# A change to a kernel

A Trainium2 kernel in Tile for eight cores. Each change is traced through the code before it is run; then its result is given, and at the end why.

## The inputs

From the reference program:

~~~python
kernel_name = 'mk_xattn_ffn_d1_seqx_r4_4e5ba6'
~~~

The reference program's inputs, by name, type and shape, before any split over the cores:

~~~text
x: bfloat16 [8, 112, 256]
ctx_768: bfloat16 [8, 375, 192]
L0_xattn_Wq: bfloat16 [256, 256]
L0_xattn_bq: bfloat16 [256]
L0_xattn_Wk: bfloat16 [192, 256]
L0_xattn_bk: bfloat16 [256]
L0_xattn_Wv: bfloat16 [192, 256]
L0_xattn_bv: bfloat16 [256]
L0_xattn_Wo: bfloat16 [256, 256]
L0_xattn_bo: bfloat16 [256]
L0_ffn_W_exp: bfloat16 [256, 1024]
L0_ffn_b_exp: bfloat16 [1024]
L0_ffn_up_weights: bfloat16 [10, 512, 2, 2]
L0_ffn_up_bias: bfloat16 [1024]
L0_ffn_down_weights: bfloat16 [10, 512, 2, 2]
L0_ffn_W_con: bfloat16 [1024, 256]
L0_ffn_b_con: bfloat16 [256]
L0_ffn_down_bias: bfloat16 [256]
~~~

## The kernel

This version passes the check below.

~~~python
import numpy as np
import ml_dtypes
import concourse.bass as bass
from concourse import masks, mybir
BF = mybir.dt.bfloat16
F32 = mybir.dt.float32
ALU = mybir.AluOpType
ACTF = mybir.ActivationFunctionType
T, D, S, CK, H, DH = 112, 256, 375, 192, 16, 16
KP, NCH = 125, 3
I32 = mybir.dt.int32
ET = mybir.EngineType
LENG = [ET.PE, ET.Activation, ET.DVE]
ENGS = {ET.PE, ET.Activation, ET.DVE, ET.Pool, ET.SP}
ALLC = ("core_a", "core_b", "hbm")
def input_shard_spec():
    return {
        "x": (ALLC, None, None),
        "ctx_768": (ALLC, None, None),
        "L0_ffn_W_exp": (None, ALLC),
        "L0_ffn_b_exp": (ALLC,),
        "L0_ffn_up_bias": (ALLC,),
    }
def _block_consts():
    c = np.zeros((128, 7 * 128 + 127), np.float32)
    b, r = np.arange(128)[:, None] // 64, np.arange(128)[:, None] % 64
    i = np.arange(128)[None, :]
    for s in range(7):
        c[:, 128 * s : 128 * s + 128] = ((i >> (s + 1)) == (r >> s)) & (((i >> s) & 1) == b)
        n = 1 << s
        c[:, 896 + n - 1 : 896 + 2 * n - 1] = (r % n) == np.arange(n)[None, :]
    return c.astype(ml_dtypes.bfloat16)
def _sel_consts():
    c = np.zeros((8, 24, 4, 28), np.float32)
    for core in range(8):
        k0, k1, k2 = core & 1, (core >> 1) & 1, core >> 2
        for i0 in range(2):
            c[core, 8 + 2 * k1 + k0, 2 * k2 + i0, i0] = 1
            c[core, 12 + 2 * k2 + k1, 2 * i0 + k0, 14 + i0] = 1
            for i1 in range(2):
                c[core, 4 + 2 * i0 + k0, 2 * k1 + i1, 2 + 2 * i1 + i0] = 1
                c[core, 12 + 4 + 2 * k2 + i0, 2 * i1 + k1, 14 + 2 + 2 * i1 + i0] = 1
                for i2 in range(2):
                    c[core, 2 * i0 + i1, 2 * k0 + i2, 6 + 4 * i2 + 2 * i1 + i0] = 1
                    c[core, 12 + 8 + 2 * i1 + i0, 2 * i2 + k2, 14 + 6 + 4 * i2 + 2 * i1 + i0] = 1
    return c.reshape(8 * 24, 112).astype(ml_dtypes.bfloat16)
SAFE = 72.0
PIECES = ((0, 48), (48, 80), (80, 112))
QUARTER = float(0x3E800000)
def kernel(tc, ins, outs):
    nc = tc.nc
    out = outs[0]
    V, A, G, PE, SP = nc.vector, nc.scalar, nc.gpsimd, nc.tensor, nc.sync
    consts = _block_consts()
    ctab = nc.inline_tensor(np.ascontiguousarray(consts[:, 0:896]), name="ctab")
    dtab = nc.inline_tensor(np.ascontiguousarray(consts[:, 896:]), name="dtab")
    stab = nc.inline_tensor(_sel_consts(), name="stab")
    with (
        tc.sbuf_pool(name="sb", bufs=1) as sb,
        tc.psum_pool(name="ps", bufs=2) as psS,
        tc.psum_pool(name="po", bufs=1) as psO,
        tc.psum_pool(name="pm", bufs=2) as psM,
        tc.psum_pool(name="pf", bufs=1) as psF,
    ):
        def pm(shape, dt=F32):
            return psM.tile(shape, dt, name="pm")
        def pf(shape, dt=F32):
            return psF.tile(shape, dt, name="pf")
        def psc_tile(p=128):
            return psS.tile([p, 2, 512], F32, name="psc")
        def st(shape, dt, name):
            return sb.tile(shape, dt, name=name)
        x_sb = st([T, D], BF, "x_sb")
        ctx_sb = st([KP, NCH, CK], BF, "ctx_sb")
        cst = st([128, 896], BF, "cst")
        dlt = st([128, 127], BF, "dlt")
        sel = st([24, 112], BF, "sel")
        wq = st([128, 2, D], BF, "wq")
        wk = st([96, 2, D], BF, "wk")
        wv = st([96, 2, D], BF, "wv")
        wo = st([128, 2, D], BF, "wo")
        bcol = [st([128, 2], BF, f"bcol{i}") for i in range(2)]
        b32 = [st([128, 2], F32, f"b32{i}") for i in range(2)]
        bvb = st([KP, D], BF, "bvb")
        bxb = st([T, 2, D], BF, "bxb")
        bor = st([1, D], BF, "bor")
        bcd = st([T, D], F32, "bcd")
        x1c = st([T, D], F32, "x1c")
        wex = st([128, 2, 128], BF, "wex")
        wexT = st([128, 257], BF, "wexT")
        wco = st([128, 8, D], BF, "wco")
        upb = st([128, 1], BF, "upb")
        upf = st([128, 1], F32, "upf")
        ubc = st([128, 1], F32, "ubc")
        ubj = st([128, 8], F32, "ubj")
        callr = st([128, 8], F32, "callr")
        w789r = st([24, 512], BF, "w789r")
        wrow = st([14, 256], BF, "wrow")
        idt = st([128, 128], BF, "idt")
        hmask = st([128, 4], BF, "hmask")
        vaug = st([KP, NCH, H, 17], BF, "vaug")
        zer = st([128, 512], BF, "zer")
        dummy = st([1, 2], F32, "dummy")
        epst = st([T, 1], F32, "epst")
        hm8 = st([128, 8], BF, "hm8")
        absb = st([128, 2], BF, "absb")
        kmax = [st([128, 1], F32, f"kmax{i}") for i in range(2)]
        qmax = [st([128, 1], BF, f"qmax{i}") for i in range(2)]
        hk = [st([128, 8], BF, f"hk{i}") for i in range(2)]
        bmax = [st([KP, 1], F32, f"bmax{i}") for i in range(2)]
        shf = st([KP, 1], F32, "shf")
        scl = st([1, 2], I32, "scl")
        sreg = [A.alloc_register(f"sreg{i}") for i in range(2)]
        ones1 = st([1, T], BF, "ones1")
        flag = st([1, 1], I32, "flag")
        ident = idt[:]
        ws = (ins["L0_ffn_up_weights"], ins["L0_ffn_down_weights"])
        g_s = st([128, 257], BF, "g_s")
        g_r = st([128, 8, 257], BF, "g_r")
        u_s = st([128, 257], BF, "u_s")
        u_r = st([128, 8, 257], BF, "u_r")
        d_s = st([128, D], BF, "d_s")
        d_r = st([128, 8, D], BF, "d_r")
        y_s = st([T, D], BF, "y_s")
        y_r = st([T, 8, D], BF, "y_r")
        kT = [st([128, KP * NCH], BF, f"kT{i}") for i in range(2)]
        qb = st([128, 2, 4, T], BF, "qb")
        ctxT = st([96, 2, KP * NCH], BF, "ctxT")
        xnT = st([128, 2, T], BF, "xnT")
        attn = st([T, H, DH], BF, "attn")
        rden = st([T, H], F32, "rden")
        attnT = st([128, 2, T], BF, "attnT")
        xn2T = st([128, 2, T], BF, "xn2T")
        gT = st([128, 8, T], BF, "gT")
        def col(i):
            return ins[i].rearrange("(k p) -> p k", k=2)
        def lnorm(src, name, after_stats=None):
            sta = st([T, 6], F32, name + "st")
            mv = st([T, 2], F32, name + "mv")
            sd = st([T, 1], F32, name + "sd")
            rs = st([T, 1], F32, name + "rs")
            o = st([T, D], BF, name + "o")
            V.bn_stats(out=sta[:], in_=src)
            V.bn_aggr(out=mv[:], in_=sta[:])
            A.activation(sd[:], mv[:, 1:2], ACTF.Sqrt, bias=epst[:])
            if after_stats:
                after_stats()
            V.reciprocal(rs[:], sd[:])
            V.tensor_scalar(out=o[:], in0=src, scalar1=mv[:, 0:1], scalar2=rs[:], op0=ALU.subtract, op1=ALU.mult)
            return o
        cctx = tc.collective(
            replica_groups=[list(range(8))],
            shared_outs=[g_r[:], u_r[:], d_r[:], y_r[:]],
            sems=3 + len(PIECES),
        )
        with tc.manual_schedule(engines=ENGS), cctx as cc:
            def rowb(n, p):
                return ins[n].rearrange("(o n) -> o n", o=1).to_broadcast([p, D])
            A.dma_start(out=x_sb[:], in_=ins["x"][0])
            SP.dma_start(out=ctx_sb[:], in_=ins["ctx_768"][0].rearrange("(p c) d -> p c d", c=NCH))
            A.dma_start(out=wk[:], in_=ins["L0_xattn_Wk"].rearrange("(k p) n -> p k n", k=2))
            A.dma_start(out=wq[:], in_=ins["L0_xattn_Wq"].rearrange("(k p) n -> p k n", k=2))
            masks.make_identity(nc, idt[:])
            G.dma_start(out=bcol[1][:], in_=col("L0_xattn_bk"))
            G.dma_start(out=bcol[0][:], in_=col("L0_xattn_bq"))
            G.memset(ones1[:], 1.0)
            pid = SP.partition_id()
            for m in range(2):
                SP.dma_start(out=wrow[7 * m : 7 * m + 7, :], in_=ws[m][0:7, bass.ds(pid * 64, 64)].rearrange("s r a b -> s (r a b)"))
            SP.dma_start(out=dlt[:], in_=dtab[:, :])
            SP.dma_start(out=cst[:], in_=ctab[:, :])
            SP.dma_start(out=wv[:], in_=ins["L0_xattn_Wv"].rearrange("(k p) n -> p k n", k=2))
            for m in range(2):
                SP.dma_start(out=w789r[12 * m : 12 * m + 12, :], in_=ws[m][7:10].rearrange("s (q p) a b -> (s q) (p a b)", q=4))
            SP.dma_start(out=sel[:], in_=stab[bass.ds(pid * 24, 24), :])
            SP.dma_start(out=bvb[:], in_=rowb("L0_xattn_bv", KP))
            SP.dma_start(out=wex[:], in_=ins["L0_ffn_W_exp"].rearrange("(k p) n -> p k n", k=2))
            SP.dma_start(out=wexT[:, 256:257], in_=ins["L0_ffn_b_exp"].rearrange("(p o) -> p o", o=1))
            SP.dma_start(out=wco[:], in_=ins["L0_ffn_W_con"].rearrange("(g p) c -> p g c", g=8))
            SP.dma_start(out=wo[:], in_=ins["L0_xattn_Wo"].rearrange("(k p) n -> p k n", k=2))
            SP.dma_start(out=bor[:], in_=ins["L0_xattn_bo"].rearrange("(o n) -> o n", o=1))
            SP.dma_start(out=upb[:], in_=ins["L0_ffn_up_bias"].rearrange("(p o) -> p o", o=1))
            for i, n in enumerate(("L0_ffn_b_con", "L0_ffn_down_bias")):
                SP.dma_start(out=bxb[:, i], in_=rowb(n, T))
            V.memset(zer[:], 0.0)
            V.memset(dummy[:], 1.0)
            V.memset(epst[:], 1e-5)
            def fill(n, out):
                for i in range(4 * n):
                    PE.matmul(out[:, 128 * (i % 4) : 128 * (i % 4) + 128], zer[:, 0 : out.shape[0]], zer[:, 0:128], start=True, stop=True)
            A.activation(dummy[:, 1:2], dummy[:, 0:1], ACTF.Sqrt)
            V.tensor_reduce(out=hmask[:], in_=idt[:].rearrange("p (s h e) -> p h s e", s=2, h=4), axis=mybir.AxisListType.XY, op=ALU.max)
            V.memset(vaug[:, :, :, 16:17], 1.0)
            V.tensor_reduce(out=hm8[:], in_=idt[:].rearrange("p (h e) -> p h e", e=16), axis=mybir.AxisListType.X, op=ALU.max)
            V.tensor_single_scalar(out=hm8[:], in_=hm8[:], scalar=-0.25, op=ALU.mult)
            def ctx_t():
                pcs = [pm([96, NCH, 128], BF), pf([96, NCH, 128], BF)]
                for k in range(2):
                    for c in range(NCH):
                        PE.transpose(pcs[k][:, c, 0:KP], ctx_sb[:, c, 96 * k : 96 * k + 96], ident[:KP, :KP])
                ctv = ctxT[:].rearrange("p k (c n) -> p k c n", c=NCH)
                return ctv, pcs
            def kproj(g, pk, k):
                PE.matmul(pk, wk[:, k, 128 * g : 128 * g + 128], ctxT[:, k], start=(k == 0), stop=(k == 1))
            def kevac(g, pk):
                V.tensor_scalar(out=kT[g][:], in0=pk, scalar1=b32[1][:, g : g + 1], scalar2=None, op0=ALU.add)
            def qproj(g, pq):
                for k in range(2):
                    PE.matmul(pq[:], wq[:, k, 128 * g : 128 * g + 128], xnT[:, k], start=(k == 0), stop=(k == 1))
            def qevac(g, pq):
                V.scalar_tensor_tensor(
                    out=qb[:, g],
                    in0=pq[:].unsqueeze(1).to_broadcast([128, 4, T]),
                    scalar=b32[0][:, g : g + 1],
                    in1=hmask[:].unsqueeze(2).to_broadcast([128, 4, T]),
                    op0=ALU.add,
                    op1=ALU.mult,
                )
            def kbound(i):
                V.tensor_reduce(out=kmax[i][:], in_=kT[i][:], axis=mybir.AxisListType.X, op=ALU.max, apply_absolute_value=True)
            def khead(i):
                V.tensor_scalar(out=hk[i][:], in0=hm8[:], scalar1=kmax[i][:], scalar2=None, op0=ALU.mult)
            def qbound(g, pq):
                V.tensor_reduce(out=qmax[g][:], in_=pq[:], axis=mybir.AxisListType.X, op=ALU.max, apply_absolute_value=True)
            def bound(g, pb):
                PE.matmul(pb, qmax[g][:].to_broadcast([128, KP]), hk[g][:], start=True, stop=False)
                PE.matmul(pb, absb[:, g : g + 1].to_broadcast([128, KP]), hk[g][:], start=False, stop=True)
            def shift(i, pb):
                V.tensor_reduce(out=bmax[i][:], in_=pb, axis=mybir.AxisListType.X, op=ALU.min)
                if i == 0:
                    V.tensor_scalar(out=shf[:], in0=bmax[i][:], scalar1=SAFE, scalar2=0.0, op0=ALU.add, op1=ALU.min)
                V.tensor_scalar(out=scl[:, i : i + 1], in0=bmax[i][0:1, :], scalar1=-SAFE, scalar2=QUARTER, op0=ALU.is_ge, op1=ALU.mult)
            def vproj(c, pv):
                for k in range(2):
                    PE.matmul(pv, ctxT[:, k, KP * c : KP * c + KP], wv[:, k], start=(k == 0), stop=(k == 1))
            def vevac(c, pv):
                V.tensor_tensor(
                    out=vaug[:, c, :, 0:16],
                    in0=pv.rearrange("p (h d) -> p h d", h=H),
                    in1=bvb[:].rearrange("p (h d) -> p h d", h=H),
                    op=ALU.add,
                )
            pe, ps = {}, {}
            def scores(g, c):
                psc = psc_tile(KP)
                for q in range(2):
                    PE.matmul(
                        psc[:, q, 0:448],
                        kT[g][64 * q : 64 * q + 64, KP * c : KP * c + KP],
                        qb[64 * q : 64 * q + 64, g],
                        start=True,
                        stop=True,
                    )
                ps[g, c] = psc
            def exps(g, c):
                psc = ps[g, c]
                pexp = st([KP, 8, T], BF, f"pexp{g}{c}")
                src, dst = psc[:, :, 0:448], pexp[:].rearrange("p (q h) t -> p q (h t)", q=2)
                if g == 0 and c == 0:
                    A.activation(dst, src, ACTF.Exp, bias=shf[:], scale=0.25)
                else:
                    A.activation(dst, src, ACTF.Exp, scale=sreg[g])
                pe[g, c] = pexp
            def pvmm(g, c, po):
                for h in range(8):
                    PE.matmul(po[:, 8 * g + h], pe[g, c][:, h], vaug[:, c, 8 * g + h], start=(g == 0 and c == 0 and h == 0), stop=(g == 1 and c == 2 and h == 7))
            def norm(po):
                V.reciprocal(rden[:], po[:, :, 16])
                V.tensor_tensor(out=attn[:], in0=po[:, :, 0:16], in1=rden[:].unsqueeze(2).to_broadcast([T, H, 16]), op=ALU.mult)
                pa = pm([128, 2, T], BF)
                for g in range(2):
                    PE.transpose(pa[:, g], attn[:, 8 * g : 8 * g + 8].rearrange("p h d -> p (h d)"), ident[:T, :T])
                V.tensor_copy(attnT[:], pa[:])
            wsel = st([128, 2, 2, 7], BF, "wsel")
            wexp = st([128, 508], BF, "wexp")
            c78 = st([128, 2, 2, 2], F32, "c78")
            call = st([128, 2, 2, 4], F32, "call")
            c7s = st([128, 2, 14], F32, "c7s")
            dc = st([128, 2, 8, 128], BF, "dc")
            ta = st([128, 2, 64], F32, "ta")
            tb = st([128, 2, 64], F32, "tb")
            mfull = st([128, 2, 128], BF, "mfull")
            mdT = st([128, 128], BF, "mdT")
            xs = st([128, 256], BF, "xs")
            def pick():
                pw = pf([128, 2, 14])
                for a in range(2):
                    for b in range(2):
                        PE.matmul(
                            pw[64 * b : 64 * b + 64, a],
                            wrow[:].rearrange("s (r e) -> s r e", e=4)[:, :, 2 * a + b],
                            idt[0:14, 0:14],
                            start=(a == 0),
                            stop=(a == 1),
                        )
                V.tensor_copy(wsel[:].rearrange("p a m s -> p a (m s)"), pw[:])
            def expand():
                for s in range(7):
                    n = 1 << s
                    G.tensor_tensor(
                        out=wexp[:, 4 * n - 4 : 8 * n - 4].rearrange("p (m a q) -> p m a q", m=2, a=2),
                        in0=wsel[:, :, :, s].rearrange("p a m -> p m a").unsqueeze(3).to_broadcast([128, 2, 2, n]),
                        in1=dlt[:, n - 1 : 2 * n - 1].unsqueeze(1).unsqueeze(1).to_broadcast([128, 2, 2, n]),
                        op=ALU.mult,
                    )
            def compose(mid, between):
                pfs = pf([128, 508])
                for s in range(7):
                    n = 1 << s
                    seg = slice(4 * n - 4, 8 * n - 4)
                    PE.matmul(pfs[:, seg], cst[:, 128 * s : 128 * s + 128], wexp[:, seg], start=(s == 0), stop=(s == 6))
                mid()
                V.tensor_copy(ta[:, :, 0:2], pfs[:, 0:4].rearrange("p (m a) -> p m a", m=2))
                cur, nxt = ta, tb
                between = dict(between)
                for s in range(1, 7):
                    if s in between:
                        between[s]()
                    n = 1 << s
                    dst = mfull if s == 6 else nxt
                    V.tensor_tensor(
                        out=dst[:, :, 0 : 2 * n].rearrange("p m (a q) -> p m a q", a=2),
                        in0=cur[:, :, 0:n].unsqueeze(2).to_broadcast([128, 2, 2, n]),
                        in1=pfs[:, 4 * n - 4 : 8 * n - 4].rearrange("p (m a q) -> p m a q", m=2, a=2),
                        op=ALU.mult,
                    )
                    cur, nxt = nxt, cur
            def cross_mm():
                pcs = pf([128, 28])
                for e in range(4):
                    PE.matmul(pcs[:], w789r[:].rearrange("r (p e) -> r p e", e=4)[:, :, e], sel[:, 28 * e : 28 * e + 28], start=(e == 0), stop=(e == 3))
                return pcs
            def cross_evac(pcs):
                V.tensor_copy(c7s[:], pcs[:].rearrange("p (m v) -> p m v", m=2))
            def cross():
                G.tensor_tensor(
                    out=c78[:],
                    in0=c7s[:, :, 2:6].rearrange("p m (a g) -> p m a g", a=2),
                    in1=c7s[:, :, 0:2].unsqueeze(2).to_broadcast([128, 2, 2, 2]),
                    op=ALU.mult,
                )
                G.tensor_tensor(
                    out=call[:],
                    in0=c7s[:, :, 6:14].rearrange("p m (a g) -> p m a g", a=2),
                    in1=c78[:].rearrange("p m a g -> p m (a g)").unsqueeze(2).to_broadcast([128, 2, 2, 4]),
                    op=ALU.mult,
                )
            def diags_v():
                for g in range(8):
                    V.tensor_scalar(out=dc[:, 0, g], in0=ident, scalar1=call[:].rearrange("p m a g -> p m (a g)")[:, 0, g : g + 1], scalar2=None, op0=ALU.mult)
            def diags():
                G.tensor_tensor(
                    out=dc[:, 1],
                    in0=ident.unsqueeze(1).to_broadcast([128, 8, 128]),
                    in1=call[:].rearrange("p m a g -> p m (a g)")[:, 1].unsqueeze(2).to_broadcast([128, 8, 128]),
                    op=ALU.mult,
                )
            def wex_t0():
                pw = pm([128, 2, 128], BF)
                for k in range(2):
                    PE.transpose(pw[:, k], wex[:, k], ident)
                return pw
            def wex_t1(pw):
                V.tensor_copy(wexT[:, 0:256].rearrange("p (k n) -> p k n", k=2), pw[:])
            def gmap():
                pg = pf([128, 257])
                PE.matmul(pg[:], mfull[:, 0], wexT[:], start=True, stop=True)
                V.tensor_copy(g_s[:], pg[:])
            def ei(b):
                return 4 * (b & 1) + 2 * ((b >> 1) & 1) + (b >> 2)
            def pofill(n, start=False):
                for _ in range(n):
                    PE.matmul(po[:, 272:512], zer[:, 0:T], zer[:, 0:240], start=start, stop=start)
            psc0, psc1 = psc_tile(), psc_tile()
            fill(5, psc0[:, 0])
            ctv, pcs = ctx_t()
            fill(1, psc0[:, 1])
            G.tensor_copy(b32[1][:], bcol[1][:])
            G.tensor_copy(b32[0][:], bcol[0][:])
            xn = lnorm(x_sb[:], "ln1", lambda: V.tensor_copy(ctv[:, 0], pcs[0][:, :, 0:KP]))
            A.copy(ctv[:, 1], pcs[1][:, :, 0:KP])
            pk = pm([128, KP * NCH])
            px = pm([128, 2, T], BF)
            kproj(0, pk[:], 0)
            kproj(0, pk[:], 1)
            A.activation(kT[0][:], pk[:], ACTF.Identity, bias=b32[1][:, 0:1])
            A.activation(absb[:], b32[0][:], ACTF.Abs)
            A.activation(dummy[:, 1:2], kT[0][0:1, 0:1], ACTF.Exp)
            for k in range(2):
                PE.transpose(px[:, k], xn[:, 128 * k : 128 * k + 128], ident[:T, :T])
            V.tensor_copy(xnT[:], px[:])
            pick()
            expand()
            kbound(0)
            pk1 = psc1[:, 0, 0 : KP * NCH]
            pq = [pm([128, T]), pm([128, T])]
            fill(1, psc0[:, 1])
            qproj(0, pq[0])
            qbound(0, pq[0])
            khead(0)
            qevac(0, pq[0])
            kproj(1, pk1, 0)
            kproj(1, pk1, 1)
            A.activation(kT[1][:], pk1, ACTF.Identity, bias=b32[1][:, 1:2])
            qproj(1, pq[1])
            qs1 = st([128, T], BF, "qs1")
            A.activation(qs1[:], pq[1][:], ACTF.Identity, bias=b32[0][:, 1:2])
            fill(1, psc0[:, 1])
            pv = [None] * 3
            pb = psO.tile([KP, 512], F32, name="po")
            pv[0] = pb[:, 256:512]
            vproj(0, pv[0])
            bound(0, pb[:, 0:8])
            px7 = cross_mm()
            shift(0, pb[:, 0:8])
            scores(0, 0)
            exps(0, 0)
            A.reg_load(sreg[0], scl[:, 0:1])
            scores(0, 1)
            exps(0, 1)
            cross_evac(px7)
            G.tensor_tensor(out=qb[:, 1], in0=qs1[:].unsqueeze(1).to_broadcast([128, 4, T]), in1=hmask[:].unsqueeze(2).to_broadcast([128, 4, T]), op=ALU.mult)
            pv[1] = pm([KP, D])
            vproj(1, pv[1][:])
            kbound(1)
            qbound(1, qs1)
            khead(1)
            vevac(0, pv[0])
            cross()
            diags()
            po = psO.tile([T, 512], F32, name="po")
            pov = po[:, 0:272].rearrange("p (h e) -> p h e", h=H)
            pb2 = pm([KP, 8])
            bound(1, pb2[:])
            shift(1, pb2[:])
            V.tensor_scalar(out=flag[:], in0=bmax[0][0:1, :], scalar1=bmax[1][0:1, :], scalar2=-SAFE, op0=ALU.min, op1=ALU.is_lt)
            vevac(1, pv[1][:])
            pwx = []
            def mid():
                scores(0, 2)
                exps(0, 2)
                A.reg_load(sreg[1], scl[:, 1:2])
                pv[2] = pm([KP, D])
                vproj(2, pv[2][:])
                scores(1, 0)
                exps(1, 0)
                pvmm(0, 0, pov)
            def mid3():
                scores(1, 1)
                exps(1, 1)
                pwx.append(wex_t0())
                scores(1, 2)
                exps(1, 2)
            def mid6():
                wex_t1(pwx[0])
                vevac(2, pv[2][:])
            compose(mid, {3: mid3})
            mid6()
            gmap()
            n = cc.remote_dma_broadcast_einops(g_r[:], g_s[:], remote_sem=cc.sems[0], repeat="R p f -> S p R f")
            pvmm(0, 1, pov)
            diags_v()
            G.tensor_copy(upf[:], upb[:])
            G.tensor_copy(
                callr[:].rearrange("p (z y x) -> p z y x", z=2, y=2),
                call[:].rearrange("p m a g -> p m (a g)")[:, 0].rearrange("p (x y z) -> p z y x", x=2, y=2),
            )
            G.tensor_tensor(out=bcd[:], in0=bxb[:, 0], in1=bxb[:, 1], op=ALU.add)
            A.activation(dummy[:, 1:2], pe[1, 2][0:1, 0, 0:1], ACTF.Sqrt)
            pvmm(0, 2, pov)
            pvmm(1, 0, pov)
            pvmm(1, 1, pov)
            pmt = pf([128, 128], BF)
            PE.transpose(pmt[:], mfull[:, 1], ident)
            V.tensor_copy(mdT[:], pmt[:])
            unsafe = nc.values_load(flag[0:1, 0:1], engines=LENG, min_val=0, max_val=1)
            pvmm(1, 2, pov)
            V.reciprocal(rden[:], pov[:, :, 16])
            V.tensor_tensor(out=attn[:], in0=pov[:, :, 0:16], in1=rden[:].unsqueeze(2).to_broadcast([T, H, 16]), op=ALU.mult)
            px1 = pm([T, D])
            PE.matmul(px1[:], ident[:T, :T], x_sb[:], start=True, stop=False)
            PE.matmul(px1[:], ones1[:], bor[:], start=False, stop=False)
            with tc.If(unsafe > 0):
                sc = st([T, S], F32, "sc")
                mx = st([T, 1], F32, "mx")
                pr = st([T, S], BF, "pr")
                prT = st([KP, NCH, T], BF, "prT")
                rd1 = st([T, 1], F32, "rd1")
                A.activation(dummy[:, 1:2], epst[0:1, :], ACTF.Exp)
                for g in range(2):
                    for q in range(2):
                        for h in range(4):
                            hd = 8 * g + 4 * q + h
                            ps1 = pf([T, S])
                            PE.matmul(ps1[:], qb[64 * q : 64 * q + 64, g, h], kT[g][64 * q : 64 * q + 64], start=True, stop=True)
                            V.tensor_scalar(out=sc[:], in0=ps1[:], scalar1=0.25, scalar2=1e4, op0=ALU.mult, op1=ALU.min)
                            V.tensor_single_scalar(out=sc[:], in_=sc[:], scalar=-1e4, op=ALU.max)
                            V.tensor_reduce(out=mx[:], in_=sc[:], axis=mybir.AxisListType.X, op=ALU.max)
                            V.tensor_scalar(out=sc[:], in0=sc[:], scalar1=mx[:], scalar2=None, op0=ALU.subtract)
                            A.activation(pr[:], sc[:], ACTF.Exp)
                            pt1 = pf([KP, NCH, 128], BF)
                            for c in range(NCH):
                                PE.transpose(pt1[:, c, 0:T], pr[:, KP * c : KP * c + KP], ident[:T, :T])
                            V.tensor_copy(prT[:], pt1[:, :, 0:T])
                            po1 = psO.tile([T, 17], F32, name="po")
                            for c in range(NCH):
                                PE.matmul(po1[:], prT[:, c], vaug[:, c, hd], start=(c == 0), stop=(c == 2))
                            V.reciprocal(rd1[:], po1[:, 16:17])
                            V.tensor_scalar(out=attn[:, hd], in0=po1[:, 0:16], scalar1=rd1[:], scalar2=None, op0=ALU.mult)
                A.activation(dummy[:, 1:2], epst[0:1, :], ACTF.Sqrt)
            cc.wait_inc(cc.sems[0], n, acquire=[g_r[:]])
            pus = psc_tile()
            def usum(k):
                for r in range(8):
                    PE.matmul(pus[:, 0, 128 * k : 128 * k + 128], g_r[:, r, 128 * k : 128 * k + 128], dc[:, 0, ei(r)], start=(r == 0 and k == 0), stop=(r == 7 and k == 1))
            usum(0)
            pa = pm([128, 2, T], BF)
            for g in range(2):
                PE.transpose(pa[:, g], attn[:, 8 * g : 8 * g + 8].rearrange("p h d -> p (h d)"), ident[:T, :T])
            V.tensor_copy(attnT[:], pa[:])
            V.tensor_tensor_reduce(
                out=ubj[:],
                in0=g_r[:, :, 256],
                in1=callr[:],
                scale=1.0,
                scalar=upf[:],
                op0=ALU.mult,
                op1=ALU.add,
                accum_out=ubc[:],
            )
            usum(1)
            for q in range(2):
                PE.matmul(px1[:], attnT[:, q], wo[:, q], start=False, stop=(q == 1))
            V.tensor_copy(u_s[:, 256:257], ubc[:])
            A.copy(u_s[:, 0:256], pus[:, 0, 0:256])
            n1 = cc.remote_dma_broadcast_einops(u_r[:], u_s[:], remote_sem=cc.sems[1], repeat="R p f -> S p R f")
            pX = pf([128, 256])
            for g in range(8):
                PE.matmul(pX[:], dc[:, 1, g], wco[:, g], start=(g == 0), stop=(g == 7))
            xn2 = lnorm(px1[:], "ln2")
            A.copy(xs[:], pX[:])
            pd = pf([128, 256])
            PE.matmul(pd[:], mdT[:], xs[:], start=True, stop=True)
            A.copy(d_s[:], pd[:])
            n3 = cc.remote_dma_broadcast_einops(d_r[:], d_s[:], remote_sem=cc.sems[2], repeat="R p f -> S p R f")
            A.activation(dummy[:, 1:2], epst[0:1, :], ACTF.Gelu)
            px2 = pm([128, 2, T], BF)
            for k in range(2):
                PE.transpose(px2[:, k], xn2[:, 128 * k : 128 * k + 128], ident[:T, :T])
            V.tensor_copy(xn2T[:], px2[:])
            V.tensor_tensor(out=x1c[:], in0=px1[:], in1=bcd[:], op=ALU.add)
            cc.wait_inc(cc.sems[1], n1, acquire=[u_r[:]])
            cc.wait_inc(cc.sems[2], n3, acquire=[d_r[:]])
            phs = [psc_tile(), psc_tile()]
            for hh in range(2):
                PE.matmul(phs[hh][:, 0, 0:448], ident, u_r[:, 4 * hh : 4 * hh + 4, 256:257].to_broadcast([128, 4, T]), start=True, stop=False)
            py = psO.tile([T, 512], F32, name="po")
            for hh in range(2):
                for g in range(4):
                    for k in range(2):
                        PE.matmul(phs[hh][:, 0, T * g : T * g + T], u_r[:, 4 * hh + g, 128 * k : 128 * k + 128], xn2T[:, k], start=False, stop=(g == 3 and k == 1))
                A.activation(gT[:, 4 * hh : 4 * hh + 4].rearrange("p g t -> p (g t)"), phs[hh][:, 0, 0:448], ACTF.Gelu)
            py = py[:, 0:D]
            for g in range(8):
                PE.matmul(py, gT[:, g], d_r[:, g], start=(g == 0), stop=(g == 7))
            V.tensor_tensor(out=y_s[:], in0=py, in1=x1c[:], op=ALU.add)
            ns = [cc.remote_dma_broadcast_einops(y_r[a:b], y_s[a:b], remote_sem=cc.sems[3 + i], repeat="R p f -> S p R f") for i, (a, b) in enumerate(PIECES)]
            for i, (a, b) in enumerate(PIECES):
                cc.wait_inc(cc.sems[3 + i], ns[i], acquire=[y_r[a:b]])
                (SP, A, SP)[i].dma_start(out=out[:, a:b].rearrange("r p f -> p r f"), in_=y_r[a:b])
~~~

## The check

Each version is built for the chip and then run in the instruction-level simulator with its race detector on. The run must end, and the outputs must be finite and agree with the reference within bounds. A version can fail by a data race, a semaphore race, a deadlock, NaN or inf, wrong values, a read of memory that it has not written, or a refusal by the build. The simulator fills memory that was never written with NaN and refuses most reads of bytes that still belong to an earlier tile. Tile gives a tile its slot at its first write; tiles of one tag take their slots in the order in which the code first writes them, while other ready work may be reordered; a deadlock over slots is found when the kernel is built. The race detector takes semaphore waits and drains, with what follows from them, as order. Queue order serves between TensorE's matmuls and transposes, except in the row-tile case below; on another engine it does not order a compute instruction's write after an earlier compute instruction's read, whatever the distance. It also counts as data races, when nothing orders them, two engines on one PSUM bank and 32-partition quadrant, reads included; two matmuls from different row tiles of one tiling mode into one bank and quadrant; and two Pool instructions in which different Q7 cores both read or both write the same 16 partitions, the cores being counted from each operand's start partition. A wait on an engine's compute instruction covers its earlier compute instructions. Most reads of SBUF or PSUM bytes last written under another tensor's name are refused, padding included.

## Change 1, to the kernel above

~~~diff
--- before.py
+++ after.py
@@ -70,7 +70,7 @@
             return psS.tile([p, 2, 512], F32, name="psc")
         def st(shape, dt, name):
             return sb.tile(shape, dt, name=name)
-        x_sb = st([T, D], BF, "x_sb")
+        x_sb = st([T + 1, D], BF, "x_sb")
         ctx_sb = st([KP, NCH, CK], BF, "ctx_sb")
         cst = st([128, 896], BF, "cst")
         dlt = st([128, 127], BF, "dlt")
@@ -83,7 +83,6 @@
         b32 = [st([128, 2], F32, f"b32{i}") for i in range(2)]
         bvb = st([KP, D], BF, "bvb")
         bxb = st([T, 2, D], BF, "bxb")
-        bor = st([1, D], BF, "bor")
         bcd = st([T, D], F32, "bcd")
         x1c = st([T, D], F32, "x1c")
         wex = st([128, 2, 128], BF, "wex")
@@ -102,7 +101,10 @@
         zer = st([128, 512], BF, "zer")
         dummy = st([1, 2], F32, "dummy")
         epst = st([T, 1], F32, "epst")
+        neghalf = st([T, 1], F32, "neghalf")
         hm8 = st([128, 8], BF, "hm8")
+        hmf = st([128, 4], F32, "hmf")
+        hmb = st([128, 4], F32, "hmb")
         absb = st([128, 2], BF, "absb")
         kmax = [st([128, 1], F32, f"kmax{i}") for i in range(2)]
         qmax = [st([128, 1], BF, f"qmax{i}") for i in range(2)]
@@ -111,7 +113,7 @@
         shf = st([KP, 1], F32, "shf")
         scl = st([1, 2], I32, "scl")
         sreg = [A.alloc_register(f"sreg{i}") for i in range(2)]
-        ones1 = st([1, T], BF, "ones1")
+        idb = st([T + 1, T], BF, "idb")
         flag = st([1, 1], I32, "flag")
         ident = idt[:]
         ws = (ins["L0_ffn_up_weights"], ins["L0_ffn_down_weights"])
@@ -137,15 +139,14 @@
         def lnorm(src, name, after_stats=None):
             sta = st([T, 6], F32, name + "st")
             mv = st([T, 2], F32, name + "mv")
-            sd = st([T, 1], F32, name + "sd")
             rs = st([T, 1], F32, name + "rs")
             o = st([T, D], BF, name + "o")
             V.bn_stats(out=sta[:], in_=src)
             V.bn_aggr(out=mv[:], in_=sta[:])
-            A.activation(sd[:], mv[:, 1:2], ACTF.Sqrt, bias=epst[:])
+            G.tensor_single_scalar(out=rs[:], in_=mv[:, 1:2], scalar=1e-5, op=ALU.add)
+            G.tensor_tensor(out=rs[:], in0=rs[:], in1=neghalf[:], op=ALU.pow)
             if after_stats:
                 after_stats()
-            V.reciprocal(rs[:], sd[:])
             V.tensor_scalar(out=o[:], in0=src, scalar1=mv[:, 0:1], scalar2=rs[:], op0=ALU.subtract, op1=ALU.mult)
             return o
         cctx = tc.collective(
@@ -156,14 +157,15 @@
         with tc.manual_schedule(engines=ENGS), cctx as cc:
             def rowb(n, p):
                 return ins[n].rearrange("(o n) -> o n", o=1).to_broadcast([p, D])
-            A.dma_start(out=x_sb[:], in_=ins["x"][0])
+            A.dma_start(out=x_sb[0:T], in_=ins["x"][0])
             SP.dma_start(out=ctx_sb[:], in_=ins["ctx_768"][0].rearrange("(p c) d -> p c d", c=NCH))
             A.dma_start(out=wk[:], in_=ins["L0_xattn_Wk"].rearrange("(k p) n -> p k n", k=2))
             A.dma_start(out=wq[:], in_=ins["L0_xattn_Wq"].rearrange("(k p) n -> p k n", k=2))
             masks.make_identity(nc, idt[:])
             G.dma_start(out=bcol[1][:], in_=col("L0_xattn_bk"))
             G.dma_start(out=bcol[0][:], in_=col("L0_xattn_bq"))
-            G.memset(ones1[:], 1.0)
+            G.memset(idb[96 : T + 1], 1.0)
+            G.tensor_copy(idb[0:T], ident[0:T, 0:T])
             pid = SP.partition_id()
             for m in range(2):
                 SP.dma_start(out=wrow[7 * m : 7 * m + 7, :], in_=ws[m][0:7, bass.ds(pid * 64, 64)].rearrange("s r a b -> s (r a b)"))
@@ -178,17 +180,18 @@
             SP.dma_start(out=wexT[:, 256:257], in_=ins["L0_ffn_b_exp"].rearrange("(p o) -> p o", o=1))
             SP.dma_start(out=wco[:], in_=ins["L0_ffn_W_con"].rearrange("(g p) c -> p g c", g=8))
             SP.dma_start(out=wo[:], in_=ins["L0_xattn_Wo"].rearrange("(k p) n -> p k n", k=2))
-            SP.dma_start(out=bor[:], in_=ins["L0_xattn_bo"].rearrange("(o n) -> o n", o=1))
+            SP.dma_start(out=x_sb[T : T + 1], in_=ins["L0_xattn_bo"].rearrange("(o n) -> o n", o=1))
             SP.dma_start(out=upb[:], in_=ins["L0_ffn_up_bias"].rearrange("(p o) -> p o", o=1))
             for i, n in enumerate(("L0_ffn_b_con", "L0_ffn_down_bias")):
                 SP.dma_start(out=bxb[:, i], in_=rowb(n, T))
             V.memset(zer[:], 0.0)
             V.memset(dummy[:], 1.0)
             V.memset(epst[:], 1e-5)
+            V.memset(neghalf[:], -0.5)
             def fill(n, out):
                 for i in range(4 * n):
                     PE.matmul(out[:, 128 * (i % 4) : 128 * (i % 4) + 128], zer[:, 0 : out.shape[0]], zer[:, 0:128], start=True, stop=True)
-            A.activation(dummy[:, 1:2], dummy[:, 0:1], ACTF.Sqrt)
+            A.activation(dummy[:, 1:2], dummy[:, 0:1], ACTF.Exp)
             V.tensor_reduce(out=hmask[:], in_=idt[:].rearrange("p (s h e) -> p h s e", s=2, h=4), axis=mybir.AxisListType.XY, op=ALU.max)
             V.memset(vaug[:, :, :, 16:17], 1.0)
             V.tensor_reduce(out=hm8[:], in_=idt[:].rearrange("p (h e) -> p h e", e=16), axis=mybir.AxisListType.X, op=ALU.max)
@@ -208,11 +211,13 @@
                 for k in range(2):
                     PE.matmul(pq[:], wq[:, k, 128 * g : 128 * g + 128], xnT[:, k], start=(k == 0), stop=(k == 1))
             def qevac(g, pq):
+                for h in range(2, 4):
+                    A.activation(qb[:, g, h], pq[:], ACTF.Identity, bias=hmb[:, h : h + 1], scale=hmf[:, h : h + 1])
                 V.scalar_tensor_tensor(
-                    out=qb[:, g],
-                    in0=pq[:].unsqueeze(1).to_broadcast([128, 4, T]),
+                    out=qb[:, g, 0:2],
+                    in0=pq[:].unsqueeze(1).to_broadcast([128, 2, T]),
                     scalar=b32[0][:, g : g + 1],
-                    in1=hmask[:].unsqueeze(2).to_broadcast([128, 4, T]),
+                    in1=hmask[:, 0:2].unsqueeze(2).to_broadcast([128, 2, T]),
                     op0=ALU.add,
                     op1=ALU.mult,
                 )
@@ -377,15 +382,16 @@
             fill(1, psc0[:, 1])
             G.tensor_copy(b32[1][:], bcol[1][:])
             G.tensor_copy(b32[0][:], bcol[0][:])
-            xn = lnorm(x_sb[:], "ln1", lambda: V.tensor_copy(ctv[:, 0], pcs[0][:, :, 0:KP]))
+            G.tensor_copy(hmf[:], hmask[:])
+            G.tensor_scalar(out=hmb[:], in0=hmask[:], scalar1=b32[0][:, 0:1], scalar2=None, op0=ALU.mult)
+            xn = lnorm(x_sb[0:T], "ln1", lambda: V.tensor_copy(ctv[:, 0], pcs[0][:, :, 0:KP]))
             A.copy(ctv[:, 1], pcs[1][:, :, 0:KP])
             pk = pm([128, KP * NCH])
             px = pm([128, 2, T], BF)
             kproj(0, pk[:], 0)
             kproj(0, pk[:], 1)
             A.activation(kT[0][:], pk[:], ACTF.Identity, bias=b32[1][:, 0:1])
-            A.activation(absb[:], b32[0][:], ACTF.Abs)
-            A.activation(dummy[:, 1:2], kT[0][0:1, 0:1], ACTF.Exp)
+            V.scalar_tensor_tensor(out=absb[:], in0=b32[0][:], scalar=-1.0, in1=b32[0][:], op0=ALU.mult, op1=ALU.max)
             for k in range(2):
                 PE.transpose(px[:, k], xn[:, 128 * k : 128 * k + 128], ident[:T, :T])
             V.tensor_copy(xnT[:], px[:])
@@ -466,7 +472,7 @@
                 call[:].rearrange("p m a g -> p m (a g)")[:, 0].rearrange("p (x y z) -> p z y x", x=2, y=2),
             )
             G.tensor_tensor(out=bcd[:], in0=bxb[:, 0], in1=bxb[:, 1], op=ALU.add)
-            A.activation(dummy[:, 1:2], pe[1, 2][0:1, 0, 0:1], ACTF.Sqrt)
+            A.activation(dummy[:, 1:2], pe[1, 2][0:1, 0, 0:1], ACTF.Gelu)
             pvmm(0, 2, pov)
             pvmm(1, 0, pov)
             pvmm(1, 1, pov)
@@ -478,8 +484,12 @@
             V.reciprocal(rden[:], pov[:, :, 16])
             V.tensor_tensor(out=attn[:], in0=pov[:, :, 0:16], in1=rden[:].unsqueeze(2).to_broadcast([T, H, 16]), op=ALU.mult)
             px1 = pm([T, D])
-            PE.matmul(px1[:], ident[:T, :T], x_sb[:], start=True, stop=False)
-            PE.matmul(px1[:], ones1[:], bor[:], start=False, stop=False)
+            PE.matmul(px1[:], idb[:], x_sb[:], start=True, stop=False)
+            pX = pf([128, 256])
+            def xmm(lo, hi):
+                for g in range(lo, hi):
+                    PE.matmul(pX[:], dc[:, 1, g], wco[:, g], start=(g == 0), stop=(g == 7))
+            xmm(0, 3)
             with tc.If(unsafe > 0):
                 sc = st([T, S], F32, "sc")
                 mx = st([T, 1], F32, "mx")
@@ -491,14 +501,14 @@
                     for q in range(2):
                         for h in range(4):
                             hd = 8 * g + 4 * q + h
-                            ps1 = pf([T, S])
-                            PE.matmul(ps1[:], qb[64 * q : 64 * q + 64, g, h], kT[g][64 * q : 64 * q + 64], start=True, stop=True)
-                            V.tensor_scalar(out=sc[:], in0=ps1[:], scalar1=0.25, scalar2=1e4, op0=ALU.mult, op1=ALU.min)
+                            ps1 = psS.tile([T, 2, 512], F32, name="psc")[:, 0, 0:S]
+                            PE.matmul(ps1, qb[64 * q : 64 * q + 64, g, h], kT[g][64 * q : 64 * q + 64], start=True, stop=True)
+                            V.tensor_scalar(out=sc[:], in0=ps1, scalar1=0.25, scalar2=1e4, op0=ALU.mult, op1=ALU.min)
                             V.tensor_single_scalar(out=sc[:], in_=sc[:], scalar=-1e4, op=ALU.max)
                             V.tensor_reduce(out=mx[:], in_=sc[:], axis=mybir.AxisListType.X, op=ALU.max)
                             V.tensor_scalar(out=sc[:], in0=sc[:], scalar1=mx[:], scalar2=None, op0=ALU.subtract)
                             A.activation(pr[:], sc[:], ACTF.Exp)
-                            pt1 = pf([KP, NCH, 128], BF)
+                            pt1 = psS.tile([KP, NCH, 128], BF, name="psc")
                             for c in range(NCH):
                                 PE.transpose(pt1[:, c, 0:T], pr[:, KP * c : KP * c + KP], ident[:T, :T])
                             V.tensor_copy(prT[:], pt1[:, :, 0:T])
@@ -507,7 +517,7 @@
                                 PE.matmul(po1[:], prT[:, c], vaug[:, c, hd], start=(c == 0), stop=(c == 2))
                             V.reciprocal(rd1[:], po1[:, 16:17])
                             V.tensor_scalar(out=attn[:, hd], in0=po1[:, 0:16], scalar1=rd1[:], scalar2=None, op0=ALU.mult)
-                A.activation(dummy[:, 1:2], epst[0:1, :], ACTF.Sqrt)
+                A.activation(dummy[:, 1:2], epst[0:1, :], ACTF.Gelu)
             cc.wait_inc(cc.sems[0], n, acquire=[g_r[:]])
             pus = psc_tile()
             def usum(k):
@@ -534,16 +544,13 @@
             V.tensor_copy(u_s[:, 256:257], ubc[:])
             A.copy(u_s[:, 0:256], pus[:, 0, 0:256])
             n1 = cc.remote_dma_broadcast_einops(u_r[:], u_s[:], remote_sem=cc.sems[1], repeat="R p f -> S p R f")
-            pX = pf([128, 256])
-            for g in range(8):
-                PE.matmul(pX[:], dc[:, 1, g], wco[:, g], start=(g == 0), stop=(g == 7))
+            xmm(3, 8)
             xn2 = lnorm(px1[:], "ln2")
             A.copy(xs[:], pX[:])
             pd = pf([128, 256])
             PE.matmul(pd[:], mdT[:], xs[:], start=True, stop=True)
             A.copy(d_s[:], pd[:])
             n3 = cc.remote_dma_broadcast_einops(d_r[:], d_s[:], remote_sem=cc.sems[2], repeat="R p f -> S p R f")
-            A.activation(dummy[:, 1:2], epst[0:1, :], ACTF.Gelu)
             px2 = pm([128, 2, T], BF)
             for k in range(2):
                 PE.transpose(px2[:, k], xn2[:, 128 * k : 128 * k + 128], ident[:T, :T])
~~~

### Trace

1. Hunks in order.
 - `x_sb` grows to 113 rows; `bor`, `ones1` and `sd` go; `neghalf`, `hmf`, `hmb` and `idb` [113,112] are new.
 - `lnorm` replaces ACT `Sqrt` and DVE reciprocal by two Pool operations on `rs`.
 - x lands in `x_sb[0:T]`, bo in `x_sb[T:T+1]`.
 - Pool fills `idb` with `memset(idb[96:T+1])` and a copy to `idb[0:T]`.
 - The first table warm-up becomes `Exp`.
 - `qevac` gives heads 2 and 3 to ACT, heads 0 and 1 to DVE.
 - `hmf` and `hmb` are made on Pool; `absb` moves to DVE; the later `Exp` warm-up goes; `Gelu` is warmed earlier.
 - One `px1` matmul replaces two. `pX` is opened before the `If`, split 3 and 5.
 - In the `If`, `ps1` and `pt1` move from tag `pf` to tag `psc`.

2. Does row 112 of `x_sb` have a writer before PE reads it? `SP.dma_start(out=x_sb[T : T + 1], ...)` writes it, and the DMA to `x_sb[0:T]` writes the rest. `lnorm(x_sb[0:T], "ln1", ...)` reads 112 rows only, so statistics are unchanged. `PE.matmul(px1[:], idb[:], x_sb[:], start=True, stop=False)` has K=113, M=112, N=256: 1024 bytes per partition of one bank. Row 112 of `idb` is all ones, so bo is added to every token, as `ones1` and `bor` did.

3. `idb` contents: the memset covers rows 96 to 112, then the copy writes rows 0 to 111 from `ident[0:T, 0:T]`. Rows 96 to 111 must end as identity, so the copy must land second. They overlap within one tile, which is a WAW that Tile's access history tracks. Values are right when that edge is a wait.

4. Pool cores on these instructions. The check counts cores from each operand's start partition. With start 96, core 0 of the memset writes 96 to 111 and core 1 writes 112. In the copy, with start 0, core 6 writes 96 to 111 and reads `ident` there. So the two writes to 96 to 111 come from different cores; they need a real wait, which the WAW edge of step 3 can supply.

5. What of the Pool instruction in front of the memset? `masks.make_identity(nc, idt[:])` fills a 128-row tile; its body is not printed, yet `idt` starts at partition 0, so a Pool write there has core 6 on 96 to 111. The lines between it and the memset are two `G.dma_start` calls into `bcol`. The memset names a new tile, `idb`; it shares no byte with `idt` or `bcol`, so no tracked data edge makes it wait. The Trainium skill's GPSIMD page says that consecutive Pool instructions are no barrier between cores: a core begins the next instruction when its own share is finished. Core 0 may therefore write 96 to 111 while core 6 still writes `idt` there. The removed `G.memset(ones1[:], 1.0)` was at partition 0, and every other printed Pool compute operand also starts at partition 0, so this pairing is new. The check's clause speaks of the same 16 partitions, not the same bytes. This stays open as an unordered pair, provided `make_identity` writes on Pool.

6. After the copy, can later Pool operations pair with the memset? If the copy waits on the memset, later Pool instructions stand behind that wait. No second pair arises.

7. `rs`: `neghalf` is written by V before `lnorm`. `mv[:, 1:2]` is SBUF, also for ln2 where `src` is PSUM, so Pool never touches PSUM. (var+1e-5)^-0.5 equals the old value. Both operations start at partition 0, so the same cores own the same rows. Whether Pool takes `pow` in `tensor_tensor` the Trainium skill does not say; nothing printed refuses it.

8. `qevac(0)`: ACT computes q·mask + b·mask for h=2 and 3; DVE computes (q+b)·mask for h=0 and 1. `hmf` and `hmb` are written by Pool from `hmask` and `b32[0]`, ahead of this. Each ACT output is [128,112], as is `pq`. ACT and DVE both read the bank of `pq[0]`; Tile serializes two engines on one bank of one tensor. The calls show g=0 only, so column 0 in `hmb` is right; `qb[:, 1]` still comes from Pool with `qs1`.

9. `absb`: max(−b, b) = |b|, from SBUF to bf16, read by `bound` later. Exact apart from the same rounding.

10. Slots of `pf`, one buffer: `pmt` is read by `V.tensor_copy(mdT[:], pmt[:])` before `pX` is first written. The next `pf` is `pd`, after `A.copy(xs[:], pX[:])`. Does anything between take the slot? Inside the `If`, `ps1` and `pt1` now use `psc`; `pa` is `pm`, `pus` is `psc`. No circular wait. Accumulation: g=0 has start, g=7 stop, with nothing else in that bank, so the bits survive the gap.

11. Tag `psc`, two slots of two banks: all six score tiles are read by `exps` before the `If`. In the `If`, `ps1` (375 fp32, 1500 bytes) and `pt1` (3·128 bf16, 768 bytes) fit. V reads each before its slot is needed again. `pus` then takes a slot.

12. Removed waits: `sd` linked ACT to DVE; now `rs` links DVE to Pool to DVE. For ln2, Pool's two operations need `mv`, which needs `px1` complete; `px1` depends on `attnT` and `wo`, not on `xn2`. No cycle. `epst` remains written for the `dummy` reads. `Gelu` before the `If`, and again at its end, affects only table loads.

13. Weighing: arithmetic, slots and shapes close. The uncovered item is `G.memset(idb[96 : T + 1], 1.0)`, the only printed Pool operand off partition 0, behind Pool writes of `idt` with no shared bytes to force a wait. Under the check's clause on Q7 cores that is a data race, met early. The doubt is whether the builder adds that order by itself and whether `pow` is accepted. The forecast is a data race, with moderate confidence.

Verdict before the run: it fails with a data race (chance of passing: 42 in 100).

### Result

The version passed the check.

## Why change 1 passed

A near version was refused by the build:

~~~text
ValueError: I-277: Engine Pool is invalid for TensorScalarPtr instruction. Must be DVE. A scalar_tensor_tensor runs only on the Vector engine (DVE), and the compiler refuses the program. Use nc.vector.scalar_tensor_tensor
~~~

From that version to this one:

~~~diff
--- before.py
+++ after.py
@@ -144,5 +144,6 @@
             V.bn_stats(out=sta[:], in_=src)
             V.bn_aggr(out=mv[:], in_=sta[:])
-            G.scalar_tensor_tensor(out=rs[:], in0=mv[:, 1:2], scalar=1e-5, in1=neghalf[:], op0=ALU.add, op1=ALU.pow)
+            G.tensor_single_scalar(out=rs[:], in_=mv[:, 1:2], scalar=1e-5, op=ALU.add)
+            G.tensor_tensor(out=rs[:], in0=rs[:], in1=neghalf[:], op=ALU.pow)
             if after_stats:
                 after_stats()
@@ -391,5 +392,5 @@
             kproj(0, pk[:], 1)
             A.activation(kT[0][:], pk[:], ACTF.Identity, bias=b32[1][:, 0:1])
-            V.tensor_single_scalar(out=absb[:], in_=b32[0][:], scalar=0.0, op=ALU.abs_max)
+            V.scalar_tensor_tensor(out=absb[:], in0=b32[0][:], scalar=-1.0, in1=b32[0][:], op0=ALU.mult, op1=ALU.max)
             for k in range(2):
                 PE.transpose(px[:, k], xn[:, 128 * k : 128 * k + 128], ident[:T, :T])
~~~

The change could most easily have broken in `lnorm`, where the root and reciprocal move to Pool. The near version wrote them as one instruction, `G.scalar_tensor_tensor(out=rs[:], in0=mv[:, 1:2], ...)`. The build refused it: "Engine Pool is invalid for TensorScalarPtr instruction. Must be DVE." The rule that a scalar_tensor_tensor runs only on DVE comes from that message.

The passing version gives Pool two instructions instead: `G.tensor_single_scalar(... op=ALU.add)` and `G.tensor_tensor(out=rs[:], in0=rs[:], in1=neghalf[:], op=ALU.pow)`. The build accepted both. The second reads what the first wrote, through the tracked tile `rs`. All their operands start at partition 0, so each Q7 core reads only the rows of `rs` that it wrote itself; `mv` and `neghalf` come from V. Their operands are SBUF, also in "ln2", where only `src` is PSUM. The new scalar_tensor_tensor for `absb` is on V, which the message allows; the message does not concern the `abs_max` line that it replaces, and why that line went is not shown.

Row 112 closes too: `x_sb[T : T + 1]` receives bo, and the memset of `idb[96 : T + 1]` leaves ones there. The copy into `idb[0:T]` overlaps the memset on rows 96 to 111 of one tile, so Tile tracks the write-after-write. What orders that memset after `make_identity` is not in the printed lines; the simulator reported no race, and on a chip it is not run.

The trace in hindsight. Step 13 went wrong. Step 5 left the pair open, "provided `make_identity` writes on Pool"; step 13 took those Pool writes and the missing wait as given and let them carry the verdict. Step 5's core counting is right: core 0 for the memset at start 96, core 6 for a write from start 0. The hazard itself is a real rule. But the engine, the instructions and the waits of the helper are not printed, so the missing order was assumed from the lack of shared bytes. The printed lines supported an open question there, not a finding.

Step 7 named the right place and rightly left it open: it asked whether Pool takes `pow` in `tensor_tensor`, and the build accepted it. The message refuses the scalar_tensor_tensor form on Pool, which this version does not use there. Its arithmetic and its same-core argument stand. The passing version contains the memset that step 5 doubted, and the detector reported nothing.

To carry over. When arithmetic moves from ACT or DVE to Pool, check the instruction form for that engine: here a fused scalar_tensor_tensor is refused, while the same work as an add and a two-tensor `pow` builds. A suspected Q7-core overlap with a helper whose body is not printed remains a question.
